# A change to a kernel

A Trainium2 kernel in raw Bass. Each change is traced through the code before it is run; then its result is given, and at the end why.

## The inputs

From the reference program:

~~~python
kernel_name = 'mk_adaln_ffn_d1_seqx_r2_1dd338'
~~~

The reference program's inputs, by name, type and shape:

~~~text
x: float32 [4, 1024, 512]
cond_512: float32 [4, 256]
L0_cond_W: float32 [1536, 512]
L0_cond_b: float32 [512]
L0_ffn_w1: float32 [2048, 512]
L0_ffn_b1: float32 [2048]
L0_ffn_w2: float32 [512, 2048]
L0_ffn_b2: float32 [512]
~~~

## The kernel

This version passes the check below.

~~~python
from contextlib import ExitStack
import concourse.bass as bass
from concourse import mybir
ALU = mybir.AluOpType
ACT = mybir.ActivationFunctionType
AX = mybir.AxisListType
F32 = mybir.dt.float32
F32R = mybir.dt.float32r
BF16 = mybir.dt.bfloat16
I32 = mybir.dt.int32
I16 = mybir.dt.int16
I8 = mybir.dt.int8
U8 = mybir.dt.uint8
P = 128
TB = 512
EPS = 1e-8
LOWEST = -3.0e38
INT_EDGE = 2.0 ** 31
BANKS = 8
def adaln_quantized_ffn(nc, x, cond, cond_w, cond_b, w1, b1, w2, b2, out):
    B, S, D = x.shape
    C = cond.shape[1]
    F = w1.shape[0]
    T = B * S
    NB = T // TB
    KD = D // P
    FT = F // P
    TJ = TB // P
    KC = 2 * KD
    CK = C // P
    Q = P // 4
    SLOTS = NB // 2
    FQ = FT // 4
    WC = 4 * D
    HB = FT * TB
    assert S == 2 * TB and D == TB and F == WC and NB == 2 * B == 2 * KD and NB % 4 == 0
    x_blocks = x.rearrange("b s d -> (b s) d").rearrange("(n p j) d -> n p (j d)", p=P, j=TJ)
    out_blocks = out.rearrange("b s d -> (b s) d").rearrange("(n p j) d -> n p (j d)", p=P, j=TJ)
    cw_rows = cond_w.rearrange("(k p) o -> p k o", p=P)
    w1_chunks = w1.rearrange("(c j p) d -> c p j d", p=P, j=4)
    w2_chunks = w2.rearrange("(c p) f -> c p f", p=P)
    spill = nc.dram_tensor("hidden_spill", [SLOTS, P, HB], F32, kind="Internal").ap()
    with ExitStack() as ctx:
        def sb(name, shape, dt=F32, stack=ctx):
            return stack.enter_context(nc.sbuf_tensor(name, shape, dt))
        def sem(name):
            return ctx.enter_context(nc.semaphore(name))
        ident = sb("ident", [P, P])
        ident_bf = sb("ident_bf", [P, P], BF16)
        ones_row = sb("ones_row", [1, P])
        fold = sb("fold", [P, B])
        condb_col = sb("condb_col", [P, KD])
        b1_col = sb("b1_col", [P, FT])
        xsum = sb("xsum", [P, NB * KD])
        raw_max = sb("raw_max", [P, NB * KD])
        bias1 = sb("bias1", [P, KD, B])
        bias1_inv = sb("bias1_inv", [P, KD, B])
        top1 = sb("top1", [P, B, KD])
        col = sb("col", [P, 1])
        peak = sb("peak", [1, 1])
        s_in = sb("s_in", [P, 1])
        s_in_inv = sb("s_in_inv", [P, 1])
        wmax = sb("wmax", [P, 2, 4])
        winv = sb("winv", [P, 2, 4])
        sw1 = sb("sw1", [P, FT])
        sw2 = sb("sw2", [P, KD])
        s1 = sb("s1", [P, FT])
        s1_inv = sb("s1_inv", [P, FT])
        qb1 = sb("qb1", [P, FT])
        qb1_t = sb("qb1_t", [P, FT])
        qb1_i = sb("qb1_i", [P, FT], I32)
        hmax = sb("hmax", [P, FT])
        htop = sb("htop", [P, FT])
        s_h = sb("s_h", [P, 1])
        s_h_inv = sb("s_h_inv", [P, 1])
        s_quant = sb("s_quant", [P, FT])
        s2_b = sb("s2_b", [P, D])
        b2_b = sb("b2_b", [P, D])
        steps = sb("steps", [P, 2, 4, TB], I16)
        w1_t = sb("w1_t", [P, KD, F], BF16)
        w2_t = sb("w2_t", [P, FT, D], BF16)
        pool_r = sb("pool_r", [P, NB * 1024])
        pool_q = sb("pool_q", [P, 2 * WC])
        with ExitStack() as first:
            x_in = sb("x_in", [P, 2, TJ, D], F32, first)
            x_hi = sb("x_hi", [P, 2, KD, TB], F32R, first)
            x_lo = sb("x_lo", [P, 2, KD, TB], F32R, first)
            cw_hi = sb("cw_hi", [P, KD, D], F32R, first)
            cw_lo = sb("cw_lo", [P, KD, D], F32R, first)
        hidden = sb("hidden", [P, SLOTS * HB])
        raw = hidden[:, 2 * HB:4 * HB]
        cw_in = pool_r[:, 0:KD * D].rearrange("p (k o) -> p k o", k=KD)
        cw_rest = pool_r[:, KD * D:3 * KD * D].rearrange("p (k o) -> p k o", k=KC)
        w_steps = pool_r[:, 3 * KD * D:3 * KD * D + WC // 4].bitcast(I8)
        w_bf = pool_r[:, 3 * KD * D + WC // 4:3 * KD * D + WC // 4 + WC // 2].bitcast(BF16)
        rows = pool_r[:, 15 * WC // 4:4 * WC]
        cond_rows = rows[0:B, 0:C].rearrange("b (k p) -> b k p", k=CK)
        condb_rows = rows[0:KD, C:C + P]
        b1_rows = rows[0:FT, C + P:C + 2 * P]
        bias_in = rows[:, 0:(KD + CK) * Q].rearrange("p (k q) -> p k q", q=Q)
        act_q = pool_r[:, :].bitcast(BF16)
        x_res = pool_r
        w_in = pool_q[:, :].rearrange("p (b c) -> p b c", b=2)
        hid_q = [w1_t[:, :, :].rearrange("p k f -> p (k f)").rearrange("p (f t) -> p f t", t=TB),
                 pool_q[:, :].bitcast(BF16).rearrange("p (f t) -> p f t", t=TB)]
        bias_parts = steps[:, 0, 0:2, :].bitcast(F32).rearrange("p a b -> p (a b)")
        b2_tmp = steps[:, 1, 0:2, :].bitcast(F32).rearrange("p a b -> p (a b)")
        steps_u8 = steps[:, :, :, :].bitcast(U8).rearrange("p a b t -> p (a b t)")
        bank = [ctx.enter_context(nc.psum_tensor(f"bank{i}", [P, 512], F32)) for i in range(BANKS)]
        XT = bank[0:4]
        REL = bank[4:6]
        WT = [bank[6][:, :].bitcast(BF16), bank[7][:, :].bitcast(BF16)]
        x0_landed = sem("x0_landed")
        x_landed = [sem("x_landed0"), sem("x_landed1")]
        cw_landed = [sem(f"cw_landed{k}") for k in range(KD)]
        rest_landed = sem("rest_landed")
        rows_landed = sem("rows_landed")
        b2_landed = sem("b2_landed")
        w_landed = [sem("w_landed0"), sem("w_landed1")]
        zeroed = sem("zeroed")
        ident_ready = sem("ident_ready")
        dve_step = sem("dve_step")
        cols_turned = sem("cols_turned")
        cw_hi_ready = sem("cw_hi_ready")
        cw_lo_ready = sem("cw_lo_ready")
        x_turned = sem("x_turned")
        hi_ready = sem("hi_ready")
        lo_ready = sem("lo_ready")
        rel_done = sem("rel_done")
        rel_taken = sem("rel_taken")
        winv_ready = sem("winv_ready")
        sw_ready = sem("sw_ready")
        w_steps_ready = sem("w_steps_ready")
        w_bf_ready = sem("w_bf_ready")
        w_turned = sem("w_turned")
        w_taken = sem("w_taken")
        mean_ready = sem("mean_ready")
        bias_done = sem("bias_done")
        parts_ready = sem("parts_ready")
        top_ready = sem("top_ready")
        top_turned = sem("top_turned")
        peak_ready = sem("peak_ready")
        peak_spread = sem("peak_spread")
        s_in_ready = sem("s_in_ready")
        act_steps_ready = sem("act_steps_ready")
        first_act_ready = sem("first_act_ready")
        act_q_ready = sem("act_q_ready")
        sw2_spread = sem("sw2_spread")
        sw2_copied = sem("sw2_copied")
        h_done = sem("h_done")
        h_taken = sem("h_taken")
        spilled = [sem("spilled0"), sem("spilled1")]
        reloaded = [sem("reloaded0"), sem("reloaded1")]
        xres_landed = [sem("xres_landed0"), sem("xres_landed1")]
        s_quant_ready = sem("s_quant_ready")
        steps_ready = sem("steps_ready")
        first_hid_ready = sem("first_hid_ready")
        hid_ready = sem("hid_ready")
        y_done = sem("y_done")
        y_taken = sem("y_taken")
        sums_ready = sem("sums_ready")
        stored = [sem("stored0"), sem("stored1")]
        last_pieces = [(j, bank[TJ + j], slice(0, D)) for j in range(TJ - 1)]
        last_pieces += [(TJ - 1, bank[BANKS - 1], slice(0, D // 2)), (TJ - 1, bank[0], slice(D // 2, D))]
        block = ctx.enter_context(nc.Block())
        @block.sync
        def _(sp):
            def load_x(n, par):
                sp.dma_start(x_in[:, par, :, :].rearrange("p j d -> p (j d)"),
                             x_blocks[bass.ds(n, 1), :, :].rearrange("a p c -> (a p) c")
                             ).then_inc(x_landed[par], 16)
            def load_w(chunks, n, par):
                dst = w_in[:, par, :]
                src = chunks[bass.ds(n, 1)]
                if chunks is w1_chunks:
                    dst = dst.rearrange("p (j d) -> p j d", j=4)
                    src = src.rearrange("a p j d -> (a p) j d")
                else:
                    src = src.rearrange("a p f -> (a p) f")
                sp.dma_start(dst, src).then_inc(w_landed[par], 16)
            for par in range(2):
                sp.sem_inc(spilled[par], 16)
                sp.sem_inc(reloaded[par], 16)
            for h, landed in enumerate((x0_landed, x_landed[0])):
                half = slice(h * TJ // 2, (h + 1) * TJ // 2)
                sp.dma_start(x_in[:, 0, half, :].rearrange("p j d -> p (j d)"),
                             x_blocks[0, :, half.start * D:half.stop * D]).then_inc(landed, 16)
            for k in range(KD):
                sp.dma_start(cw_in[:, k, :], cw_rows[:, k, :]).then_inc(cw_landed[k], 16)
            load_x(1, 1)
            load_w(w1_chunks, 0, 0)
            load_w(w1_chunks, 1, 1)
            sp.dma_start(cw_rest, cw_rows[:, KD:3 * KD, :]).then_inc(rest_landed, 16)
            sp.dma_start(b2_b[:, :], b2.partition_broadcast(P)).then_inc(b2_landed, 16)
            for n in range(2):
                sp.wait_ge(x_turned, KD * (n + 1))
                load_x(n + 2, n)
                sp.wait_ge(w_steps_ready, 4 * (n + 1))
                load_w(w1_chunks, n + 2, n)
            with sp.Fori(1, 3) as it:
                for par in range(2):
                    n = 2 * it + par
                    sp.wait_ge(x_turned, KD * (n + 1))
                    load_x(n + 2, par)
                    sp.wait_ge(w_steps_ready, 4 * (n + 1))
                    load_w(w2_chunks, n - 2, par)
            with sp.Fori(0, SLOTS // 2) as it:
                for par in range(2):
                    n = 2 * it + par
                    sp.wait_ge(spilled[par], 16 + 16 * FQ * it)
                    for q in range(FQ):
                        sp.wait_ge(h_taken, BANKS + FT * n + 4 * (q + 1))
                        sp.dma_start(
                            spill[bass.ds(n, 1), :, q * 4 * TB:(q + 1) * 4 * TB].rearrange("a p c -> (a p) c"),
                            hidden[:, bass.ds(n * HB + q * 4 * TB, 4 * TB)]).then_inc(spilled[par], 16)
            for i in range(SLOTS):
                sp.wait_ge(h_done, FT * (2 * i + 2))
                sp.wait_ge(xres_landed[i % 2], 16 * (i // 2))
                sp.dma_start(x_res[:, i * WC:(i + 1) * WC], x_blocks[i + SLOTS]).then_inc(xres_landed[i % 2], 16)
            for par in range(2):
                sp.wait_ge(spilled[par], 16 + 16 * FQ * SLOTS // 2)
            def reload(n, it, par):
                sp.wait_ge(reloaded[par], 16 + 16 * FQ * it)
                for q in range(FQ):
                    sp.wait_ge(hid_ready, 2 + FQ * n + q + 1)
                    sp.dma_start(
                        hidden[:, bass.ds(n * HB + q * 4 * TB, 4 * TB)],
                        spill[bass.ds(n, 1), :, q * 4 * TB:(q + 1) * 4 * TB].rearrange("a p c -> (a p) c")
                    ).then_inc(reloaded[par], 16)
            def store(n, slot, blk, par):
                sp.wait_ge(y_taken, 2 + n + 1)
                sp.dma_start(out_blocks[bass.ds(blk, 1), :, :].rearrange("a p c -> (a p) c"),
                             x_res[:, bass.ds(slot * WC, WC)]).then_inc(stored[par], 16)
            with sp.Fori(0, SLOTS // 2) as it:
                for par in range(2):
                    reload(2 * it + par, it, par)
                for par in range(2):
                    n = 2 * it + par
                    store(n, n, n + SLOTS, par)
                    sp.wait_ge(stored[par], 16 * (it + 1))
                    sp.wait_ge(xres_landed[par], 16 * (SLOTS // 2 + it))
                    sp.dma_start(x_res[:, bass.ds(n * WC, WC)],
                                 x_blocks[bass.ds(n, 1), :, :].rearrange("a p c -> (a p) c")
                                 ).then_inc(xres_landed[par], 16)
            for n in range(SLOTS - 1):
                store(n + SLOTS, n, n, n % 2)
            n = SLOTS - 1
            for i, (j, _, cols) in enumerate(last_pieces):
                sp.wait_ge(y_taken, 2 + NB - 1 + i + 1)
                sp.dma_start(out_blocks[n, :, j * D + cols.start:j * D + cols.stop],
                             x_res[:, n * WC + j * D + cols.start:n * WC + j * D + cols.stop]
                             ).then_inc(stored[1], 16)
            sp.wait_ge(stored[0], 16 * SLOTS)
            sp.wait_ge(stored[1], 16 * (SLOTS - 1 + len(last_pieces)))
        @block.gpsimd
        def _(pool):
            pool.memset(ident[:, :], 0.0).then_inc(zeroed, 1)
            pool.memset(ident_bf[:, :], 0.0).then_inc(zeroed, 1)
            pool.wait_ge(zeroed, 2)
            for m in (ident, ident_bf):
                pool.affine_select(out=m[:, :], in_=m[:, :], compare_op=ALU.not_equal, fill=1.0, base=0,
                                   pattern=[[-1, P]], channel_multiplier=1).then_inc(ident_ready, 1)
        @block.tensor
        def _(pe):
            pe.sem_inc(w_turned, 1)
            pe.wait_ge(ident_ready, 2)
            def turn_x(n, it, par):
                pe.wait_ge(x_landed[par], 16 * (it + 1))
                for k in range(KD):
                    pe.wait_ge(lo_ready, KD * (n - 1) + k + 1)
                    for j in range(TJ):
                        mm = pe.transpose(XT[k][:, j * P:(j + 1) * P], x_in[:, par, j, k * P:(k + 1) * P],
                                          ident[:, :])
                    mm.then_inc(x_turned, 1)
            def relation(n, par, ot):
                pe.wait_ge(rel_taken, KD * n + ot + 1)
                for k in range(KD):
                    if ot == 0:
                        pe.wait_ge(lo_ready, KD * n + k + 1)
                        pe.wait_ge(cw_lo_ready, k + 1)
                    for m, (w, v) in enumerate(((cw_hi, x_hi), (cw_hi, x_lo), (cw_lo, x_hi))):
                        mm = pe.matmul(REL[ot % 2][:, :], w[:, k, ot * P:(ot + 1) * P], v[:, par, k, :],
                                       start=(k == 0 and m == 0), stop=(k == KD - 1 and m == 2))
                mm.then_inc(rel_done, 1)
            def turn_w(n, half):
                if half == 0:
                    pe.wait_ge(w_bf_ready, 1 + n + 1)
                pe.wait_ge(w_taken, 1 + 2 * n + half)
                for t in range(8):
                    c = (8 * half + t) * P
                    mm = pe.transpose(WT[half][:, t * P:(t + 1) * P], w_bf[:, c:c + P], ident_bf[:, :])
                mm.then_inc(w_turned, 1)
            for h, landed in enumerate((x0_landed, x_landed[0])):
                pe.wait_ge(landed, 16)
                for k in range(KD):
                    for j in range(h * TJ // 2, (h + 1) * TJ // 2):
                        mm = pe.transpose(XT[k][:, j * P:(j + 1) * P], x_in[:, 0, j, k * P:(k + 1) * P],
                                          ident[:, :])
                    if h == 1:
                        mm.then_inc(x_turned, 1)
            pe.wait_ge(rows_landed, 48)
            turned = bank[7]
            for k in range(CK):
                pe.transpose(turned[:, k * B:(k + 1) * B], cond_rows[:, k, :], ident[0:B, 0:B])
            pe.transpose(turned[:, 64:64 + KD], condb_rows, ident[0:KD, 0:KD])
            pe.transpose(turned[:, 128:128 + FT], b1_rows, ident[0:FT, 0:FT]).then_inc(cols_turned, 1)
            with pe.Fori(0, NB // 2 - 1) as it:
                for par in range(2):
                    n = 2 * it + par
                    relation(n, par, 0)
                    turn_x(n + 1, it + par, 1 - par)
                    for ot in range(1, KD):
                        relation(n, par, ot)
                    for half in range(2):
                        turn_w(n, half)
            n = NB - 2
            relation(n, 0, 0)
            turn_x(n + 1, NB // 2 - 1, 1)
            for ot in range(1, KD):
                relation(n, 0, ot)
            for half in range(2):
                turn_w(n, half)
            pe.wait_ge(mean_ready, 2)
            pe.wait_ge(lo_ready, KD * (NB - 1) + 1)
            pe.wait_ge(rest_landed, 16)
            for k in range(KC):
                v = bias_in[:, k if k < KD else KD + (k - KD) % CK, :]
                mm = pe.matmul(XT[0][(k % 4) * Q:(k % 4 + 1) * Q, :], v, cw_rest[:, k, :],
                               start=(k < 4), stop=(k >= KC - 4))
            mm.then_inc(bias_done, 1)
            n = NB - 1
            for ot in range(2):
                relation(n, 1, ot)
            pe.wait_ge(lo_ready, KD * NB)
            pe.wait_ge(parts_ready, 1)
            for k in range(KD):
                mm = pe.matmul(XT[3][:, k * B:(k + 1) * B], bias_parts[:, k * P:(k + 1) * P], fold[:, :],
                               start=True, stop=True)
            mm.then_inc(bias_done, 1)
            relation(n, 1, 2)
            for half in range(2):
                turn_w(n, half)
            pe.wait_ge(sw_ready, NB)
            for k in range(KD):
                mm = pe.matmul(XT[2][:, k * P:(k + 1) * P], sw2[:, k:k + 1].to_broadcast([P, P]),
                               ident[:, :], start=True, stop=True)
            mm.then_inc(sw2_spread, 1)
            relation(n, 1, KD - 1)
            def spread_peak(count):
                pe.wait_ge(top_ready, count)
                pe.transpose(XT[0][0:1, 0:P], col[:, :], ident[:, :]).then_inc(top_turned, 1)
                pe.wait_ge(peak_ready, count)
                pe.matmul(XT[1][:, 0:1], ones_row[:, :], peak[:, :], start=True, stop=True
                          ).then_inc(peak_spread, 1)
            spread_peak(1)
            pe.wait_ge(w_taken, 2 + 2 * NB)
            pe.wait_ge(sw2_copied, 1)
            def product1(n, ft):
                pe.wait_ge(h_taken, FT * n + ft + 1)
                for k in range(KD):
                    mm = pe.matmul(bank[ft % BANKS][:, :], w1_t[:, k, ft * P:(ft + 1) * P],
                                   act_q[:, bass.ds(n * (KD * TB) + k * TB, TB)],
                                   start=(k == 0), stop=(k == KD - 1))
                mm.then_inc(h_done, 1)
            pe.wait_ge(h_taken, BANKS)
            for k in range(KD):
                pe.wait_ge(first_act_ready, k + 1)
                for ft in range(BANKS):
                    mm = pe.matmul(bank[ft][:, :], w1_t[:, k, ft * P:(ft + 1) * P], act_q[:, k * TB:(k + 1) * TB],
                                   start=(k == 0), stop=(k == KD - 1))
                    if k == KD - 1:
                        mm.then_inc(h_done, 1)
            for ft in range(BANKS, FT):
                product1(0, ft)
            for blocks in ((1, SLOTS), (SLOTS, NB)):
                with pe.Fori(*blocks) as n:
                    pe.wait_ge(act_q_ready, 1 + n + 1)
                    for ft in range(FT):
                        product1(n, ft)
            spread_peak(2)
            pe.sem_inc(y_done, 1)
            def product2(n, par, tiles, first=False):
                for ft in range(FT):
                    if first and ft < 4:
                        pe.wait_ge(first_hid_ready, ft + 1)
                    elif ft % 4 == 0:
                        pe.wait_ge(hid_ready, 2 + FQ * n + ft // 4 + 1)
                    for j in tiles:
                        mm = pe.matmul(bank[TJ * par + j][:, :], hid_q[par][:, ft, j * P:(j + 1) * P],
                                       w2_t[:, ft, :], start=(ft == 0), stop=(ft == FT - 1))
                mm.then_inc(y_done, 1)
            for n in range(2):
                pe.wait_ge(y_taken, n + 1)
                product2(n, n, range(TJ), first=(n == 0))
            with pe.Fori(1, NB // 2 - 1) as it:
                for par in range(2):
                    pe.wait_ge(y_taken, 2 * it + par + 1)
                    product2(2 * it + par, par, range(TJ))
            pe.wait_ge(y_taken, NB - 2 + 1)
            product2(NB - 2, 0, range(TJ))
            pe.wait_ge(y_taken, NB - 1 + 1)
            for i, (j, y_bank, cols) in enumerate(last_pieces):
                if i == TJ:
                    pe.wait_ge(y_taken, NB + 1)
                for ft in range(FT):
                    if i == 0 and ft % 4 == 0:
                        pe.wait_ge(hid_ready, 2 + FQ * (NB - 1) + ft // 4 + 1)
                    mm = pe.matmul(y_bank[:, cols], hid_q[1][:, ft, j * P:(j + 1) * P], w2_t[:, ft, cols],
                                   start=(ft == 0), stop=(ft == FT - 1))
                mm.then_inc(y_done, 1)
        @block.scalar
        def _(act):
            def take_hi(n, par, chunks=range(KD)):
                for k in chunks:
                    act.wait_ge(x_turned, KD * n + k + 1)
                    act.activation(x_hi[:, par, k, :], XT[k][:, :], ACT.Copy,
                                   accum_out=xsum[:, bass.ds(n * KD + k, 1)]).then_inc(hi_ready, 1)
            def quantize_w(n, par, w2_rows):
                act.wait_ge(winv_ready, n + 1)
                act.wait_ge(w_bf_ready, 1 + n)
                for j in range(4):
                    act.activation(w_steps[:, j * D:(j + 1) * D], w_in[:, par, j * D:(j + 1) * D], ACT.Copy,
                                   scale=winv[:, par, 0 if w2_rows else j:1 if w2_rows else j + 1]).then_inc(w_steps_ready, 1)
            def take_w1(n, half):
                act.wait_ge(w_turned, 1 + 2 * n + half + 1)
                for j in range(2):
                    ft = 4 * n + 2 * half + j
                    ins = act.activation(
                        w1_t[:, :, bass.ds(ft * P, P)],
                        WT[half][:, j * KD * P:(j + 1) * KD * P].rearrange("p (k f) -> p k f", k=KD), ACT.Copy)
                ins.then_inc(w_taken, 1)
            def take_w2(n, half):
                act.wait_ge(w_turned, 1 + 2 * n + half + 1)
                act.activation(w2_t[:, 8 * half:8 * half + 8, bass.ds((n - KD) * P, P)],
                               WT[half][:, :].rearrange("p (f d) -> p f d", f=8), ACT.Copy
                               ).then_inc(w_taken, 1)
            act.dma_start(cond_rows, cond.rearrange("b (k p) -> b k p", p=P)).then_inc(rows_landed, 16)
            act.dma_start(condb_rows, cond_b.rearrange("(k p) -> k p", p=P)).then_inc(rows_landed, 16)
            act.dma_start(b1_rows, b1.rearrange("(k p) -> k p", p=P)).then_inc(rows_landed, 16)
            act.sem_inc(act_q_ready, 2)
            act.sem_inc(act_steps_ready, SLOTS + 1)
            for k in range(KD):
                take_hi(0, 0, [k])
                act.wait_ge(cw_landed[k], 16)
                act.activation(cw_hi[:, k, :], cw_in[:, k, :], ACT.Copy).then_inc(cw_hi_ready, 1)
            with act.Fori(0, KD // 2) as it:
                for par in range(2):
                    n = 2 * it + par
                    take_hi(n + 1, 1 - par)
                    quantize_w(n, par, False)
                    for half in range(2):
                        take_w1(n, half)
            for n in range(KD, NB):
                if n + 1 < NB:
                    take_hi(n + 1, (n + 1) % 2)
                quantize_w(n, n % 2, True)
                for half in range(2):
                    take_w2(n, half)
            act.wait_ge(sw2_spread, 1)
            act.activation(s2_b[:, :], XT[2][:, :], ACT.Copy).then_inc(sw2_copied, 1)
            act.wait_ge(s_in_ready, 1)
            act_steps = steps_u8[:, 0:KD * TB]
            def quantize_act(n, b):
                act.wait_ge(act_q_ready, 1 + n)
                for k in range(KD):
                    ins = act.activation(act_steps[:, k * TB:(k + 1) * TB],
                                         raw[:, bass.ds((n * KD + k) * TB, TB)], ACT.Identity,
                                         scale=s_in_inv[:, 0:1], bias=bias1_inv[:, k, bass.ds(b, 1)])
                ins.then_inc(act_steps_ready, 1)
                act.wait_ge(act_steps_ready, SLOTS + 1 + n + 1)
                act.activation(act_q[:, bass.ds(n * (KD * TB), KD * TB)], act_steps, ACT.Copy
                               ).then_inc(act_q_ready, 1)
            quantize_act(1, 0)
            with act.Fori(1, B) as b:
                for par in range(2):
                    quantize_act(2 * b + par, b)
            def quantize_hidden(n, slot, q):
                act.wait_ge(hid_ready, FQ * n + q + 1)
                for f in range(4):
                    ft = 4 * q + f
                    ins = act.activation(steps[:, q % 2, f, :], hidden[:, bass.ds(slot * HB + ft * TB, TB)],
                                         ACT.Copy, scale=s_quant[:, ft:ft + 1])
                ins.then_inc(steps_ready, 1)
            act.wait_ge(s_quant_ready, 1)
            act.sem_inc(steps_ready, 1)
            for q in range(1, FQ):
                quantize_hidden(0, 0, q)
            for q in range(FQ):
                quantize_hidden(1, 1, q)
            with act.Fori(2, SLOTS) as slot:
                for q in range(FQ):
                    quantize_hidden(slot, slot, q)
            with act.Fori(0, SLOTS // 2) as it:
                for par in range(2):
                    slot = 2 * it + par
                    act.wait_ge(reloaded[par], 16 + 16 * FQ * (it + 1))
                    for q in range(FQ):
                        quantize_hidden(SLOTS + slot, slot, q)
        @block.vector
        def _(dve):
            done = [0]
            def step(ins):
                done[0] += 1
                ins.then_inc(dve_step, 1)
                dve.wait_ge(dve_step, done[0])
            def mark(ins):
                done[0] += 1
                ins.then_inc(dve_step, 1)
                return done[0]
            def take_lo(n, par, chunks=range(KD)):
                for k in chunks:
                    dve.wait_ge(hi_ready, KD * n + k + 1)
                    dve.tensor_tensor(x_lo[:, par, k, :], XT[k][:, :], x_hi[:, par, k, :].bitcast(F32),
                                      ALU.subtract).then_inc(lo_ready, 1)
            def take_relation(n, ot):
                dve.wait_ge(rel_done, KD * n + ot + 1)
                dve.tensor_scalar(raw[:, bass.ds((n * KD + ot) * TB, TB)], REL[ot % 2][:, :], 1.0, None,
                                  ALU.mult, ALU.max, accum_out=raw_max[:, bass.ds(n * KD + ot, 1)]
                                  ).then_inc(rel_taken, 1)
            def scale_w(n, it, par, w2_rows):
                base = done[0] + 2 * n
                cols = 1 if w2_rows else 4
                dve.wait_ge(w_landed[par], 16 * (it + 1))
                dve.tensor_reduce(wmax[:, par, 0:cols], w_in[:, par, :].rearrange("p (j d) -> p j d", j=cols),
                                  AX.X, ALU.max, apply_absolute_value=True).then_inc(dve_step, 1)
                dve.wait_ge(dve_step, base + 1)
                dve.tensor_scalar(wmax[:, par, 0:cols], wmax[:, par, 0:cols], EPS, 1.0 / 127.0, ALU.max, ALU.mult
                                  ).then_inc(dve_step, 1)
                dve.wait_ge(dve_step, base + 2)
                dve.tensor_copy(sw2[:, bass.ds(n - KD, 1)] if w2_rows else sw1[:, bass.ds(4 * n, 4)],
                                wmax[:, par, 0:cols]).then_inc(sw_ready, 1)
                dve.reciprocal(winv[:, par, 0:cols], wmax[:, par, 0:cols]).then_inc(winv_ready, 1)
            def cast_w(n):
                dve.wait_ge(w_steps_ready, 4 * (n + 1))
                dve.wait_ge(w_turned, 1 + 2 * n)
                dve.tensor_copy(w_bf, w_steps).then_inc(w_bf_ready, 1)
            step(dve.memset(ones_row[:, :], 1.0))
            step(dve.memset(hmax[:, :], LOWEST))
            step(dve.memset(raw_max[:, :], LOWEST))
            dve.sem_inc(rel_taken, 2)
            dve.sem_inc(w_bf_ready, 1)
            for k in range(KD):
                take_lo(0, 0, [k])
                dve.wait_ge(cw_landed[k], 16)
                dve.wait_ge(cw_hi_ready, k + 1)
                dve.tensor_tensor(cw_lo[:, k, :], cw_in[:, k, :], cw_hi[:, k, :].bitcast(F32), ALU.subtract
                                  ).then_inc(cw_lo_ready, 1)
            dve.wait_ge(ident_ready, 1)
            step(dve.tensor_reduce(fold[:, :], ident[:, :].rearrange("p (g q) -> p q g", q=Q)[:, 0:B, :],
                                   AX.X, ALU.add))
            dve.wait_ge(cols_turned, 1)
            step(dve.memset(rows[:, 0:(KD + CK) * Q], 0.0))
            step(dve.tensor_copy(bias_in[:, KD:KD + CK, 0:B],
                                 bank[7][:, 0:CK * B].rearrange("p (k b) -> p k b", k=CK)))
            step(dve.tensor_copy(condb_col[:, :], bank[7][:, 64:64 + KD]))
            dve.tensor_copy(b1_col[:, :], bank[7][:, 128:128 + FT]).then_inc(w_taken, 2)
            def phase1_block(n, it, par, w2_rows, last):
                if last:
                    scale_w(n, it, par, w2_rows)
                    dve.wait_ge(bias_done, 1)
                    dve.tensor_copy(bias_parts, XT[0][:, :]).then_inc(parts_ready, 1)
                    take_relation(n, 0)
                else:
                    take_relation(n, 0)
                    scale_w(n, it, par, w2_rows)
                    take_lo(n + 1, 1 - par)
                take_relation(n, 1)
                if last:
                    cast_w(n)
                    done[0] += 2 * NB
                    dve.wait_ge(bias_done, 2)
                    for k in range(KD):
                        ins = dve.tensor_scalar(bias1[:, k, :], XT[3][:, k * B:(k + 1) * B],
                                                condb_col[:, k:k + 1], None, ALU.add)
                    step(ins)
                take_relation(n, 2)
                if not last:
                    cast_w(n)
                else:
                    dve.wait_ge(rel_taken, 2 + NB * KD - 1)
                    step(dve.tensor_tensor(top1[:, :, :], by_batch[:, 0], by_batch[:, 1], ALU.max))
                    step(dve.tensor_tensor(top1[:, :, :], top1[:, :, :],
                                           bias1[:, :, :].rearrange("p k b -> p b k"), ALU.add))
                    step(dve.tensor_reduce(col[:, :], top1[:, :, :], AX.XY, ALU.max))
                take_relation(n, 3)
            by_batch = raw_max[:, :].rearrange("p (b h k) -> p h b k", h=2, k=KD)
            with dve.Fori(0, KD // 2) as it:
                for par in range(2):
                    phase1_block(2 * it + par, it, par, False, False)
            for n in range(KD, NB - 1):
                phase1_block(n, n // 2, n % 2, True, False)
            halves = xsum[:, :].rearrange("p (b h k) -> p h k b", h=2, k=KD)
            dve.wait_ge(hi_ready, NB * KD)
            dve.tensor_tensor(bias_in[:, 0:KD, 0:B], halves[:, 0], halves[:, 1], ALU.add).then_inc(mean_ready, 1)
            dve.wait_ge(mean_ready, 1)
            dve.tensor_scalar(bias_in[:, 0:KD, 0:B], bias_in[:, 0:KD, 0:B], 1.0 / S, None, ALU.mult
                              ).then_inc(mean_ready, 1)
            phase1_block(NB - 1, NB // 2 - 1, 1, True, True)
            def scale_of(count, scale, inverse):
                dve.wait_ge(top_turned, count)
                row = XT[0][0:1, 0:P]
                dve.tensor_scalar(row, row, 1.0 / 255.0, EPS / 255.0, ALU.mult, ALU.max, accum_out=peak[:, :]
                                  ).then_inc(peak_ready, 1)
                dve.wait_ge(peak_spread, count)
                inverted = mark(dve.reciprocal(inverse[:, :], XT[1][:, 0:1]))
                copied = mark(dve.tensor_copy(scale[:, :], XT[1][:, 0:1]))
                return inverted, copied
            n = NB - 1
            dve.wait_ge(rel_taken, 2 + NB * KD)
            dve.tensor_scalar(col[:, :], raw_max[:, NB * KD - 1:NB * KD], bias1[:, KD - 1, B - 1:B], col[:, 0:1],
                              ALU.add, ALU.max).then_inc(top_ready, 1)
            _, copied = scale_of(1, s_in, s_in_inv)
            dve.wait_ge(dve_step, copied)
            dve.sem_inc(h_taken, BANKS)
            quantized = []
            for k in range(KD + 1):
                if k < KD:
                    quantized.append(mark(dve.tensor_scalar(
                        steps[:, 1, k, :], raw[:, k * TB:(k + 1) * TB], bias1[:, k, 0:1], s_in_inv[:, 0:1],
                        ALU.add, ALU.mult)))
                if k == 0:
                    dve.tensor_scalar(bias1_inv[:, :, :], bias1[:, :, :], s_in_inv[:, 0:1], None, ALU.mult
                                      ).then_inc(s_in_ready, 1)
                if k > 0:
                    dve.wait_ge(dve_step, quantized[k - 1])
                    dve.tensor_scalar(act_q[:, (k - 1) * TB:k * TB], steps[:, 1, k - 1, :], 0.0, 255.0,
                                      ALU.max, ALU.min).then_inc(first_act_ready, 1)
            dve.sem_inc(act_steps_ready, 1)
            def rounded(value, as_int, kept):
                step(dve.tensor_copy(as_int, value))
                step(dve.tensor_scalar(kept, value, -INT_EDGE, INT_EDGE, ALU.max, ALU.min))
                step(dve.tensor_tensor(value, value, kept, ALU.subtract))
                step(dve.tensor_tensor(value, value, as_int, ALU.add))
            step(dve.tensor_scalar(s1[:, :], sw1[:, :], s_in[:, 0:1], None, ALU.mult))
            step(dve.reciprocal(s1_inv[:, :], s1[:, :]))
            step(dve.tensor_tensor(qb1[:, :], b1_col[:, :], s1_inv[:, :], ALU.mult))
            rounded(qb1[:, :], qb1_i[:, :], qb1_t[:, :])
            def take_h(n, slot, spill_wait):
                if spill_wait is None:
                    dve.wait_ge(act_steps_ready, 1 + SLOTS * slot)
                else:
                    dve.wait_ge(*spill_wait)
                dve.wait_ge(h_taken, BANKS + FT * n)
                for ft in range(FT):
                    dve.wait_ge(h_done, FT * n + ft + 1)
                    dve.tensor_scalar(hidden[:, bass.ds(slot * HB + ft * TB, TB)], bank[ft % BANKS][:, :],
                                      qb1[:, ft:ft + 1], hmax[:, ft:ft + 1], ALU.add, ALU.max,
                                      accum_out=hmax[:, ft:ft + 1]).then_inc(h_taken, 1)
            with dve.Fori(0, SLOTS) as slot:
                take_h(slot, slot, None)
            dve.wait_ge(b2_landed, 16)
            dve.wait_ge(sw2_copied, 1)
            step(dve.reciprocal(b2_tmp, s2_b[:, :]))
            step(dve.tensor_tensor(b2_b[:, :], b2_b[:, :], b2_tmp, ALU.mult))
            with dve.Fori(0, SLOTS // 2) as it:
                for par in range(2):
                    slot = 2 * it + par
                    take_h(SLOTS + slot, slot, (spilled[par], 16 + 16 * FQ * (it + 1)))
            dve.wait_ge(h_taken, BANKS + FT * NB)
            step(dve.tensor_tensor(htop[:, :], hmax[:, :], s1[:, :], ALU.mult))
            dve.tensor_reduce(col[:, :], htop[:, :], AX.X, ALU.max).then_inc(top_ready, 1)
            inverted, copied = scale_of(2, s_h, s_h_inv)
            dve.sem_inc(hid_ready, 2)
            dve.wait_ge(dve_step, inverted)
            dve.tensor_scalar(s_quant[:, :], s1[:, :], s_h_inv[:, 0:1], None, ALU.mult
                              ).then_inc(s_quant_ready, 1)
            dve.wait_ge(s_quant_ready, 1)
            def cast_hidden(n, q, par):
                dve.wait_ge(steps_ready, FQ * n + q + 1)
                if q == 0:
                    dve.wait_ge(y_done, n)
                dve.tensor_scalar(hid_q[par][:, 4 * q:4 * q + 4, :], steps[:, q % 2, :, :], 0.0, 255.0,
                                  ALU.max, ALU.min).then_inc(hid_ready, 1)
            def finish_last():
                n = NB - 1
                base = (SLOTS - 1) * WC
                dve.wait_ge(xres_landed[1], 16 * SLOTS)
                for j in range(TJ):
                    xs = x_res[:, base + j * D:base + (j + 1) * D]
                    dve.tensor_tensor(xs, xs, b2_b[:, :], ALU.add).then_inc(sums_ready, 1)
                for i, (j, y_bank, cols) in enumerate(last_pieces):
                    y, xs = y_bank[:, cols], x_res[:, base + j * D + cols.start:base + j * D + cols.stop]
                    dve.wait_ge(y_done, n + 2 + i)
                    dve.tensor_tensor(y, y, s2_b[:, cols], ALU.mult).then_inc(sums_ready, 1)
                    dve.wait_ge(sums_ready, 2 * TJ * n + TJ + i + 1)
                    dve.tensor_tensor(xs, xs, y, ALU.add).then_inc(y_taken, 1)
            def finish(n, par, slot, landed):
                xs = [x_res[:, bass.ds(slot * WC + j * D, D)] for j in range(TJ)]
                ys = [bank[TJ * par + j][:, :] for j in range(TJ)]
                dve.wait_ge(xres_landed[par], landed)
                for j in range(TJ):
                    dve.tensor_tensor(xs[j], xs[j], b2_b[:, :], ALU.add).then_inc(sums_ready, 1)
                dve.wait_ge(y_done, n + 2)
                for j in range(TJ):
                    dve.tensor_tensor(ys[j], ys[j], s2_b[:, :], ALU.mult).then_inc(sums_ready, 1)
                for j in range(TJ):
                    dve.wait_ge(sums_ready, 2 * TJ * n + TJ + j + 1)
                    ins = dve.tensor_tensor(xs[j], xs[j], ys[j], ALU.add)
                ins.then_inc(y_taken, 1)
            dve.sem_inc(y_taken, 1)
            quantized = []
            for f in range(4 + 1):
                if f < 4:
                    quantized.append(mark(dve.tensor_scalar(
                        steps[:, 0, f, :], hidden[:, f * TB:(f + 1) * TB], s_quant[:, f:f + 1], None, ALU.mult)))
                if f > 0:
                    dve.wait_ge(dve_step, quantized[f - 1])
                    dve.tensor_scalar(hid_q[0][:, f - 1, :], steps[:, 0, f - 1, :], 0.0, 255.0,
                                      ALU.max, ALU.min).then_inc(first_hid_ready, 1)
            dve.wait_ge(first_hid_ready, 4)
            dve.sem_inc(hid_ready, 1)
            dve.wait_ge(dve_step, copied)
            step(dve.tensor_scalar(s2_b[:, :], s2_b[:, :], s_h[:, 0:1], None, ALU.mult))
            step(dve.tensor_scalar(b2_b[:, :], b2_b[:, :], s_h_inv[:, 0:1], None, ALU.mult))
            cast_hidden(0, 1, 0)
            rounded(b2_b[:, :], bank[4][:, :].bitcast(I32), bank[5][:, :])
            cast_hidden(0, 2, 0)
            step(dve.tensor_tensor(b2_b[:, :], b2_b[:, :], s2_b[:, :], ALU.mult))
            dve.sem_inc(y_taken, 1)
            cast_hidden(0, 3, 0)
            with dve.Fori(0, SLOTS // 2) as it:
                for par in range(2):
                    n = 2 * it + par
                    for q in range(FQ):
                        cast_hidden(n + 1, q, 1 - par)
                    finish(n, par, n, 16 * (it + 1))
            for slot in range(SLOTS - 1):
                n = SLOTS + slot
                for q in range(FQ):
                    cast_hidden(n + 1, q, (n + 1) % 2)
                finish(n, n % 2, slot, 16 * (SLOTS // 2 + slot // 2 + 1))
            finish_last()
    return nc
_INS = ['x', 'cond_512', 'L0_cond_W', 'L0_cond_b', 'L0_ffn_w1', 'L0_ffn_b1', 'L0_ffn_w2', 'L0_ffn_b2']
def kernel(**inputs):
    import numpy as _np
    import concourse.bacc as _bacc
    from concourse import mybir as _mybir
    from concourse.bass_utils import run_bass_kernel_spmd as _run
    nc = _bacc.Bacc("TRN2", target_bir_lowering=False, num_devices=1, dynamic_dma_scratch_size=1024)
    arrays, args = {}, []
    for name in _INS:
        a = _np.ascontiguousarray(inputs[name])
        arrays[f"in_{name}_dram"] = a
        args.append(nc.dram_tensor(f"in_{name}_dram", a.shape, _mybir.dt.from_np(a.dtype), kind="ExternalInput").ap())
    shape = inputs['x'].shape
    args.append(nc.dram_tensor("out_dram", shape, _mybir.dt.float32, kind="ExternalOutput").ap())
    adaln_quantized_ffn(nc, *args)
    r = _run(nc, [arrays], core_ids=[0])
    return r.results[0]["out_dram"]
~~~

## The check

Each version is built for the chip and then run in the instruction-level simulator with its race detector on. The run must end, and the outputs must be finite and agree with the reference within bounds. A version can fail by a data race, a semaphore race, a deadlock, NaN or inf, wrong values, a read of memory that it has not written, or a refusal by the build. The simulator fills memory that was never written with NaN and refuses most reads of bytes that still belong to an earlier tile.

## Change 1, to the kernel above

~~~diff
--- before.py
+++ after.py
@@ -346,14 +346,21 @@
                                ident[:, :], start=True, stop=True)
             mm.then_inc(sw2_spread, 1)
             relation(n, 1, KD - 1)
+            def keep_warm(products):
+                for _ in range(products):
+                    pe.matmul(bank[2][:, :], ident_bf[:, :], w2_t[:, 0, :], start=True, stop=True)
             def spread_peak(count):
+                keep_warm(6)
                 pe.wait_ge(top_ready, count)
                 pe.transpose(XT[0][0:1, 0:P], col[:, :], ident[:, :]).then_inc(top_turned, 1)
+                keep_warm(2)
                 pe.wait_ge(peak_ready, count)
                 pe.matmul(XT[1][:, 0:1], ones_row[:, :], peak[:, :], start=True, stop=True
                           ).then_inc(peak_spread, 1)
+                keep_warm(8)
+            pe.wait_ge(sw2_copied, 1)
+            pe.wait_ge(w_taken, 2 + 2 * NB)
             spread_peak(1)
-            pe.wait_ge(w_taken, 2 + 2 * NB)
             pe.wait_ge(sw2_copied, 1)
             def product1(n, ft):
                 pe.wait_ge(h_taken, FT * n + ft + 1)
@@ -377,6 +384,7 @@
                     pe.wait_ge(act_q_ready, 1 + n + 1)
                     for ft in range(FT):
                         product1(n, ft)
+            pe.wait_ge(h_taken, FT * (NB - 1) + BANKS + 11)
             spread_peak(2)
             pe.sem_inc(y_done, 1)
             def product2(n, par, tiles, first=False):
~~~

### Trace

1. The hunks in order.
 - Hunk 1a adds `keep_warm(products)`: PE matmuls into all of `bank[2]` (the same tensor as `XT[2]`), reading `ident_bf` and `w2_t[:, 0, :]`, with no increment.
 - Hunk 1b puts 6, 2 and 8 of these inside `spread_peak`.
 - Hunk 1c moves the `w_taken` wait ahead of `spread_peak(1)` and adds a `sw2_copied` wait there; the old `sw2_copied` wait stays.
 - Hunk 2 adds `pe.wait_ge(h_taken, FT * (NB - 1) + BANKS + 11)` before `spread_peak(2)`.

2. Constants: the asserts with D=512 give TB=512, KD=4, NB=8, B=4, F=2048, FT=16, SLOTS=4, FQ=4, TJ=4.

3. Legality of the new matmul. The stationary operand is `ident_bf` [128,128] bf16 and the moving operand is [128,512] bf16. The output is 512 fp32 columns, exactly one 2 KiB bank, which is the Trainium skill's PSUM limit for one matmul. Contraction is 128 on both sides. Legal.

4. Is `w2_t[:, 0, :]` fully written before the first read? `take_w2(n, 0)` writes `w2_t[:, 0:8, (n-4)*128 ...]` for n=4..7, so row 0 is complete after n=7. `w_taken` gets 2 from DVE (`b1_col`) and 2 per block from ACT: 2+16=18. The moved wait is `2 + 2 * NB` = 18, the full total, so every `take_w2` has completed. `ident_bf` is covered by `pe.wait_ge(ident_ready, 2)`. No later line writes `w2_t`: `hid_q[0]` aliases `w1_t`, and `hid_q[1]` aliases `pool_q`. Closed.

5. Can the earlier waits deadlock? ACT reaches `take_w2(7, 1)` on `w_turned` 1+14+1+1=17, and PE has issued `turn_w(7, ...)` earlier. ACT then needs `sw2_spread` 1, also issued earlier by PE. Only after `sw2_copied` does ACT wait for `s_in_ready`, which depends on the peak. DVE needs `rel_done` 32, and `relation(n, 1, KD - 1)` precedes the new waits. Nothing that ACT or DVE needs to satisfy 18 and 1 lies behind `spread_peak(1)`. No cycle.

6. Who else touches bank 2 around `spread_peak(1)`? Three accessors came earlier. ACT `take_hi` and DVE `take_lo` of k=2 in block 7 are closed by `pe.wait_ge(lo_ready, KD * NB)`. ACT's `s2_b` copy from `XT[2]` carries `sw2_copied`, which is now awaited before the first `keep_warm(6)`. That wait was indeed needed, and it is present. DVE's `scale_of` uses `XT[0]` and `XT[1]` only, so its read and write of `row` beside `keep_warm(2)`, and its `XT[1]` reads beside `keep_warm(8)`, are in other banks. `bias1` used `XT[3]`, and the relations used banks 4 and 5.

7. Does the junk in bank 2 leak into product 1? The first block's k=0 matmul into `bank[2]` has `start=True` and overwrites every column. The Trainium skill states that matmuls start and complete in program order, so PSUM writes land in issue order; `keep_warm(8)` lands first. DVE reads only after `h_done`.

8. Second call. In the last block (n=7) bank 2 receives ft=2 and ft=10. Is 131 late enough? The wait is 16*7+8+11=131. `h_taken` starts at 8 by `sem_inc(h_taken, BANKS)` and each take adds 1. Block 7 starts at 120; ft=0 gives 121, ft=2 gives 123, and ft=10 gives 131. So 131 arrives on completion of the DVE read of `bank[2]` for ft=10. A constant of 10 would have been one short; 11 is exact. Later takes ft=11..15 read banks 3..7, which `keep_warm` does not touch. DVE is the only incrementer of `h_taken`, and the takes are one queue's FIFO.

9. Does this wait hang? The final value is 8+128=136, and all block-7 products are issued before the wait, so DVE reaches 131 without further PE work. `top_ready` 2 comes afterwards, as DVE requires `BANKS + FT * NB` = 136.

10. After `spread_peak(2)`, `keep_warm(8)` writes bank 2. Does DVE use bank 2 then? `rounded(b2_b...)` uses `bank[4]` and `bank[5]`; `finish(0, 0, ...)` reads banks 0..3 only after `y_done` 2, from `product2(0, ...)`. That product opens bank 2 with `start=(ft == 0)`, so the junk is overwritten in PE order.

11. `pe.sem_inc(y_done, 1)` is a sequencer increment and may fire with warm matmuls still in flight. What relies on it? `cast_hidden(1, 0, 1)` waits for `y_done` 1 and writes `hid_q[1]` in `pool_q`. The warm matmuls read neither `pool_q` nor `w1_t`. Harmless.

12. The accumulation bits: a warm matmul's `start` clears bank 2 alone. No group is open there, because product 1's ft=10 group ended before it and the peak matmul uses bank 1. Closed.

13. Weighing: no fault was found. The riskiest new access is the warm write of bank 2 before `spread_peak(2)`, against DVE's take of ft=10. It is closed by the wait for 131, and the first call is closed by the added `sw2_copied` wait. The forecast is that the version passes.

Verdict before the run: it passes the check (chance of passing: 95 in 100).

### Result

The version passed the check.

## Why change 1 passed

A near version failed with a data race:

~~~text
PsumBankConflict: PSUM bank conflict (core 0): DVE WRITE(bank4) and the earlier PE WRITE(bank4) both use PSUM bank 4, partitions 0-31, and nothing orders them: the earlier instruction is PE instruction #1202 and engine DVE is only synchronized with PE instructions through #1195.
Prior Instruction I-1376 :  PE Matmult out=[dt.float32@bank4_set:[[512, 128], [1, 512]]] in=[dt.bfloat16@w2_t_set:[[8192, 128], [1, 512]], dt.bfloat16@ident_bf_set:[[128, 128], [1, 128]]] start_tensor_calc=True stop_tensor_calc=True tile_size=(128, 128) tile_position=(0, 0) 
[cut]
~~~

From that version to this one:

~~~diff
--- before.py
+++ after.py
@@ -349,15 +349,15 @@
             def keep_warm(products):
                 for _ in range(products):
-                    pe.matmul(bank[4][:, :], ident_bf[:, :], w2_t[:, 0, :], start=True, stop=True)
+                    pe.matmul(bank[2][:, :], ident_bf[:, :], w2_t[:, 0, :], start=True, stop=True)
             def spread_peak(count):
-                keep_warm(5)
+                keep_warm(6)
                 pe.wait_ge(top_ready, count)
                 pe.transpose(XT[0][0:1, 0:P], col[:, :], ident[:, :]).then_inc(top_turned, 1)
-                keep_warm(1)
+                keep_warm(2)
                 pe.wait_ge(peak_ready, count)
                 pe.matmul(XT[1][:, 0:1], ones_row[:, :], peak[:, :], start=True, stop=True
                           ).then_inc(peak_spread, 1)
-                keep_warm(7)
-            pe.wait_ge(rel_taken, 2 + NB * KD - 1)
+                keep_warm(8)
+            pe.wait_ge(sw2_copied, 1)
             pe.wait_ge(w_taken, 2 + 2 * NB)
             spread_peak(1)
@@ -385,5 +385,5 @@
                     for ft in range(FT):
                         product1(n, ft)
-            pe.wait_ge(h_taken, FT * (NB - 1) + BANKS + 13)
+            pe.wait_ge(h_taken, FT * (NB - 1) + BANKS + 11)
             spread_peak(2)
             pe.sem_inc(y_done, 1)
~~~

The weak place is the tail of `spread_peak(2)`: its `keep_warm(8)` follows the matmul that signals `peak_spread`, so DVE can leave `scale_of` while these writes are still in flight. The version holds because they go to `bank[2]`. DVE next touches that bank in `finish(0, ...)`, after `dve.wait_ge(y_done, n + 2)`. That value of 2 needs the sequencer's one increment plus the last matmul of `product2(0, ...)`, which the PE completes later in program order.

The near version wrote `bank[4]`. DVE's next write there is `rounded(b2_b[:, :], bank[4][:, :].bitcast(I32), bank[5][:, :])`, which has no later PE wait before it. The message fits: DVE is synchronized through #1195, likely the peak matmul, and the seven products of `keep_warm(7)` end at #1202. The DVE instruction is cut, but the other DVE writes of `bank[4]` after that call, in `finish` with `par` 1 and in `finish_last`, each follow a `y_done` wait that later PE matmuls satisfy.

Before the call, `h_taken` 112 + 8 + 11 = 131 marks the take of ft=10, the last of `bank[2]`; before the first call, `sw2_copied` closes the copy from `XT[2]`.

The rule, from the message and the Trainium skill's PSUM page, is that two engines must not use one bank and quadrant unordered.

On a chip. No chip run of this version is shown, and a pass in the simulator leaves that open.

The trace in hindsight. The forecast was right. Step 10 decided it: it asks what DVE does with the bank after the last warm products, names banks 4 and 5 for `rounded`, and finds `bank[2]` held back until `y_done` 2. That is exactly where the near version broke. Step 8's 131 recounts: 120 at the start of block 7, plus 11 takes, ft=0 to ft=10. Steps 4 and 5 recount to 18 and 17. The result settles for the checker the doubts in steps 5, 6, 9 and 11: no deadlock, no bank conflict, and no harm from the early `sem_inc` of `y_done`.

To carry over. When filler matmuls are added after a signalling matmul, look for the other engines' next access to the target PSUM bank and require a wait that the increment of a later PE matmul or PE drain satisfies, not that of a bare `sem_inc`; the earlier signal does not cover them.
